# A change to a kernel

A Trainium2 kernel in raw Bass for eight cores. Each change is traced through the code before it is run; then its result is given, and at the end why.

## The inputs

From the reference program:

~~~python
kernel_name = 'mk_recurrent_d1_jaxref_1024_ae3cca'
def setup_inputs(seed: int = 0):
    np.random.seed(seed)
    _w = jnp.asarray
    def _L0_attn_setup():
        import jax, jax.numpy as jnp
        import numpy as np
        B_SZ, L, H, P = (4, 4096, 1024, 1024)
        R_MIN, R_MAX, MAX_PHASE = (0.0, 1.0, 6.28)
        key = jax.random.key(seed)
        ks = jax.random.split(key, 8)
        inputs = jax.random.normal(ks[0], (B_SZ, L, H), dtype=jnp.float32)
        u1 = jax.random.uniform(ks[1], (P,))
        nu = -0.5 * jnp.log(u1 * (R_MAX ** 2 - R_MIN ** 2) + R_MIN ** 2)
        nu_log = jnp.log(nu)
        u2 = jax.random.uniform(ks[2], (P,))
        theta_log = jnp.log(MAX_PHASE * u2)
        B_re = jax.random.normal(ks[3], (P, H)) * jnp.sqrt(0.5 / P)
        B_im = jax.random.normal(ks[4], (P, H)) * jnp.sqrt(0.5 / P)
        C_re = jax.random.normal(ks[5], (H, P)) * jnp.sqrt(1.0 / H)
        C_im = jax.random.normal(ks[6], (H, P)) * jnp.sqrt(1.0 / H)
        D = jax.random.normal(ks[7], (H,))
        diag_lambda = jnp.exp(-jnp.exp(nu_log) + 1j * jnp.exp(theta_log))
        gamma_log = jnp.log(jnp.sqrt(1.0 - jnp.abs(diag_lambda) ** 2))
        return {'inputs': inputs, 'nu_log': nu_log.astype(jnp.float32), 'theta_log': theta_log.astype(jnp.float32), 'B_re': B_re.astype(jnp.float32), 'B_im': B_im.astype(jnp.float32), 'C_re': C_re.astype(jnp.float32), 'C_im': C_im.astype(jnp.float32), 'D': D.astype(jnp.float32), 'gamma_log': gamma_log.astype(jnp.float32)}
    _L0_attn_in = _L0_attn_setup()
    def _L0_ffn_setup():
        import jax, jax.numpy as jnp
        import numpy as np
        HIDDEN = 1024
        INTER = 4096
        key = jax.random.key(seed)
        k1, k2, k3, k4, k5 = jax.random.split(key, 5)
        hidden_states = jax.random.normal(k1, (4, 2048, HIDDEN), dtype=jnp.float32)
        W1 = jax.random.normal(k2, (HIDDEN, INTER), dtype=jnp.float32) * (1.0 / np.sqrt(HIDDEN))
        b1 = jax.random.normal(k3, (INTER,), dtype=jnp.float32) * 0.02
        W2 = jax.random.normal(k4, (INTER, HIDDEN), dtype=jnp.float32) * (1.0 / np.sqrt(INTER))
        b2 = jax.random.normal(k5, (HIDDEN,), dtype=jnp.float32) * 0.02
        return {'hidden_states': hidden_states, 'W1': W1, 'b1': b1, 'W2': W2, 'b2': b2}
    _L0_ffn_in = _L0_ffn_setup()
    _d = {
        "L0_attn_inputs": _L0_attn_in["inputs"],
        "L0_attn_nu_log": _L0_attn_in["nu_log"],
        "L0_attn_theta_log": _L0_attn_in["theta_log"],
        "L0_attn_B_re": _L0_attn_in["B_re"],
        "L0_attn_B_im": _L0_attn_in["B_im"],
        "L0_attn_C_re": _L0_attn_in["C_re"],
        "L0_attn_C_im": _L0_attn_in["C_im"],
        "L0_attn_D": _L0_attn_in["D"],
        "L0_attn_gamma_log": _L0_attn_in["gamma_log"],
        "L0_ffn_W1": _L0_ffn_in["W1"],
        "L0_ffn_b1": _L0_ffn_in["b1"],
        "L0_ffn_W2": _L0_ffn_in["W2"],
        "L0_ffn_b2": _L0_ffn_in["b2"],
    }
    _x0 = _d["L0_attn_inputs"]
    _d["L0_attn_inputs"] = jax.random.normal(jax.random.fold_in(jax.random.key(seed), 1), (8, 8192, 1024), dtype=_x0.dtype)
    del _x0
    return _d
~~~

## The kernel

This version passes the check below. Parts that the changes do not touch are left out, as marked.

~~~python
import numpy as np
from contextlib import ExitStack
import concourse.bass as bass
import concourse.mybir as mybir
from concourse.bass_utils import run_bass_kernel_spmd
F32 = mybir.dt.float32
BF16 = mybir.dt.bfloat16
AF = mybir.ActivationFunctionType
ALU = mybir.AluOpType
H = 1024
I = 4096
T = 8192
N = 512
# ... lines 14 to 16 left out
TB = N // 128
EPS = 1e-5
# ... lines 19 to 21 left out
K0 = 2
# ... lines 23 to 25 left out
FIRST = (ORDER + [("W2", _i) for _i in range(4)] + [("C", 0), ("C", 1)]
         + [("W2", _i) for _i in range(4, 8)] + [("C", 2), ("C", 3)])
NCH = len(FIRST)
PLACE = {c: i for i, c in enumerate(FIRST)}
# ... lines 30 to 36 stand in the diff
N_ALL = len(STEPS)
INDEX = {c: n for n, c in enumerate(STEPS)}
SLOTS = 6
GATE_SLOT = 6
SLOT, BEFORE = [], []
_free, _last = [0, 1, 2, GATE_SLOT], {}
for _n in range(N_ALL):
    if _n == N_COPY:
# ... lines 45 to 51 stand in the diff
    BEFORE.append(_last.get(_s))
    _last[_s] = _n
CASTS, LOADS, KEEPS, ORIGS = [], [], [], []
for _n in range(N_ALL):
    _b = BEFORE[_n]
    _c, _l, _k, _o = (CASTS[_b], LOADS[_b], KEEPS[_b], ORIGS[_b]) if _b is not None else (0, 0, 0, 0)
    CASTS.append(_c + (_n < NCH))
# ... lines 59 to 65 stand in the diff
OUTS = [(0, 0, 0), (0, 0, 1), (1, 1, 0), (1, 1, 1), (1, 0, 0), (1, 0, 1), (0, 1, 0), (0, 1, 1)]
P0, P1, P2, P3 = (4, 5), (6, 7), (0, 1), (2, 3)
OUT_BANK = [P0[0], P0[1], P2[0], P2[1], P3[0], P3[1], P1[0], P1[1]]
def build_program():
    nc = bass.Bass("TRN2", target_bir_lowering=False)
    x_d = nc.dram_tensor("x", [T, H], F32, kind="ExternalInput")
    w_d = nc.dram_tensor("w", [NCH, 128, 4096], F32, kind="ExternalInput")
    par_d = nc.dram_tensor("par", [128, 56], F32, kind="ExternalInput")
    dv_d = nc.dram_tensor("Dv", [H], F32, kind="ExternalInput")
# ... lines 75 to 80 stand in the diff
        return es.enter_context(nc.sbuf_tensor(name, shape, dtype))
    def sem(name):
        return es.enter_context(nc.semaphore(name))
# ... lines 84 to 92 left out
    xt = [sb(f"xt{i}", [128, TB * H], F32) for i in range(2)]
# ... lines 94 to 104 left out
    lnp = sb("lnp", [128, 16], F32)
    lnf = sb("lnf", [128, 16], F32)
    gmv = sb("gmv", [128, 8], F32)
    ident = sb("ident", [128, 128], BF16)
    vv = [vx[:, 2 * i * N:2 * (i + 1) * N] for i in range(4)]
    xn = vx
# ... lines 111 to 114 left out
    slots = ring + [gg.bitcast(BF16)]
    xT_of = [xT, ring[3]]
    xsr_of = [xsr, ring[4]]
    xsi_of = [xsi, ring[5]]
    xn_first = [vx, ring[4]]
    PS = es.enter_context(nc.psum_tensor("PS", [128, 4096], F32))
    def bk(b, n=1):
        return PS[:, b * 512:(b + n) * 512]
    d_par = sem("d_par")
    d_rows = sem("d_rows")
    d_x0 = [sem(f"d_x0_{i}") for i in range(TB)]
    d_x = [sem(f"d_x{i}") for i in range(2)]
    d_cast = [sem(f"d_cast{i}") for i in range(SLOTS + 1)]
    d_w = [sem(f"d_w{i}") for i in range(SLOTS)]
    d_keep = [sem(f"d_keep{i}") for i in range(SLOTS + 1)]
    d_sum = [sem(f"d_sum{i}") for i in range(SLOTS)]
# ... lines 131 to 136 stand in the diff
    t_p2 = sem("t_p2")
# ... lines 138 to 145 left out
    a_vv = sem("a_vv")
    a_h1 = sem("a_h1")
    a_sqrt = sem("a_sqrt")
    a_norm = sem("a_norm")
# ... lines 150 to 156 left out
    v_eps = sem("v_eps")
    v_ln = sem("v_ln")
# ... lines 159 to 162 left out
    v_out = sem("v_out")
    v_m5 = sem("v_m5")
    v_s = sem("v_s")
    v_piece = sem("v_piece")
# ... lines 167 to 171 left out
    sdp = ab[:, 32:48]
# ... lines 173 to 179 stand in the diff
    def xt_half(k, h):
        return bass.AP(xt[k % 2], h * 512, [[TB * H, 128], [H, TB], [1, 512]])
    def consumed(n):
# ... lines 183 to 189 stand in the diff
                return (t_p2, 4 * (i // 4) + i % 4 + 1) if i % 4 < 3 else (t_w2, 2 * i + 2)
# ... lines 191 to 200 left out
        return {M1: (t_m1, 4 * kk + second + 2), M2: (end, 8 * k + 2),
                M5: (t_m5, 4 * kk + second + 2), M6: (t_m6, 4 * kk + second + 2),
                M7: (end, 8 * k + 4), M4: (end, 8 * k + 6),
# ... lines 204 to 217 stand in the diff
        if kind == "W2":
# ... lines 219 to 222 left out
    def blocks_in(n, loc, count):
        at, step = block_place(*STEPS[n][1:])
        return bass.AP(wt_d.ap().tensor, at + loc * step, [[4096, 128], [step, count], [1, 1024]])
    def fast_source(kind, i):
        if kind == "V2":
            at = 2 * LOC[PRODUCTS[i // 2]] + i % 2
            made_of = [("W2", 4 * g + 2 * (i % 2) + q) for g in range(2) for q in range(2)]
        else:
            at = 14 + LOC[PRODUCTS[i]]
            made_of = [("C", 2 * g + q) for g in range(2) for q in range(2)]
        return bass.AP(wt_d.ap().tensor, at * 128 * 4096, [[4096, 128], [1, 4096]]), made_of
    def piece_rows(t, j):
        g, s, tb = j // 8, (j % 8) // 4, j % 4
        return bass.AP(t.ap().tensor, (s * N + tb * 128) * H + g * 256,
                       [[H, 128], [512, 2], [1, 256]])
    def piece_tile(j):
        if j in (4, 5):
            return yy[:, (j - 4) * 512:(j - 3) * 512]
        if j < 8:
            return vxf[:, (j % 6) * 512:(j % 6 + 1) * 512]
        return xt[1][:, (j - 8) * 512:(j - 7) * 512]
    def halves(ap):
        return ap.rearrange("p (a b) -> p a b", a=2)
    def ended(k, bank):
        if k < K0:
            return 8 + bank + 1
# ... lines 249 to 255 stand in the diff
                if BEFORE[n] < NCH:
                    eng.wait_ge(*kept(BEFORE[n]))
        def keep(n):
            eng.wait_ge(*landed(n))
# ... lines 260 to 272 stand in the diff
            if kind in ("V2", "VC"):
                src, made_of = fast_source(kind, i)
                for c in made_of:
                    eng.wait_ge(*kept(INDEX[(0,) + c]))
            else:
                src = copy_of((kind, i))
                eng.wait_ge(*kept(INDEX[(0, kind, i)]))
            eng.dma_start(ring[SLOT[n]][:, :], src).then_inc(d_w[SLOT[n]], 16)
        for tb in range(TB):
            eng.dma_start(xt[0][:, tb * H:(tb + 1) * H],
                          bass.AP(x_d.ap().tensor, tb * 128 * H, [[H, 128], [1, H]])
                          ).then_inc(d_x0[tb], 16)
# ... lines 285 to 311 stand in the diff
                eng.dma_start(out_rows(k - 1, 0), xt_half(k - 1, 0)).then_inc(d_out[0], 16)
            if c == 7 and k > K0:
                eng.wait_ge(v_out, 8 * k)
                eng.dma_start(out_rows(k - 1, 1), xt_half(k - 1, 1)).then_inc(d_out[1], 16)
# ... lines 316 to 322 stand in the diff
                eng.dma_start(xt[(k + 1) % 2][:, :], x_rows(k + 1)
                              ).then_inc(d_x[(k + 1) % 2], 16)
        k = NSTEP - 1
        for j, (b, h, q) in enumerate(OUTS):
            tb = 2 * b + q
            eng.wait_ge(v_out, 8 * k + j + 1)
            eng.dma_start(bass.AP(out_d.ap().tensor, (k * N + tb * 128) * H + h * 512,
                                  [[H, 128], [1, 512]]),
                          xt[k % 2][:, tb * H + h * 512:tb * H + (h + 1) * 512]
                          ).then_inc(d_out[h], 16)
        eng.wait_ge(d_rows, 32)
# ... lines 334 to 340 stand in the diff
                eng.wait_ge(t_w1, 64)
# ... lines 342 to 381 stand in the diff
            eng.wait_ge(*landed(n))
            return slots[SLOT[n]]
        def transposes(k, c):
            b = xT_bank(k, c)
            src = xn_first[k] if k < K0 else xn
            if k >= K0:
                if c >= 2:
                    eng.wait_ge(a_xT, 8 * k + c - 1)
                else:
                    eng.wait_ge(v_c, ended(k - 1, b))
# ... lines 392 to 398 stand in the diff
                                  ident[:, :], start=True, stop=True)
            inst.then_inc(t_xT, 1)
        def bu_first():
# ... lines 402 to 404 left out
            for kc in range(CH):
                eng.wait_ge(a_xT, kc + 1)
                for comp in range(2):
                    inst = eng.matmul(bk(comp), w[:, comp * 1024 + kc * 128:
# ... lines 409 to 413 left out
            inst.then_inc(t_bu, 1)
        def bu_of(w, mi, p, right):
            for comp in range(2):
                for kc in range(CH):
                    o = mi * 2048 + comp * 1024 + kc * 128
                    inst = eng.matmul(bk(2 * (p % 2) + comp), w[:, o:o + 128],
                                      right[:, kc * N:(kc + 1) * N],
                                      start=(kc == 0), stop=(kc == CH - 1))
            inst.then_inc(t_bu, 1)
        def h1_of(w, ml, p, right):
            for kc in range(CH):
                o = ml * 1024 + kc * 128
                inst = eng.matmul(bk(4 + p % 4), w[:, o:o + 128],
                                  right[:, kc * N:(kc + 1) * N],
# ... lines 428 to 441 stand in the diff
                eng.wait_ge(a_h1, p - 3)
# ... lines 443 to 456 stand in the diff
            bu_pair(0, 1)
# ... lines 458 to 464 stand in the diff
                    for s in range(2):
                        for ml in range(4):
                            w1_pair(s, ch, ml)
            eng.wait_ge(a_vv, 16)
            eng.wait_ge(a_h1, 64)
# ... lines 470 to 472 left out
        def w2_pair(g):
            for q in range(4):
                w = chunk(0, "W2", 4 * g + q)
                for s in range(2):
                    for tb in range(TB):
                        b = 4 * s + tb
                        if q == 0 and g == 1:
# ... lines 480 to 486 stand in the diff
                if q < 3:
                    inst.then_inc(t_p2, 1)
        def cx_pair(g):
            if g == 0:
                eng.wait_ge(v_xs, 16)
            for q in range(2):
                w = chunk(0, "C", 2 * g + q)
                for s in range(2):
                    for tb in range(TB):
                        b = 4 * s + tb
                        if q == 0:
                            eng.wait_ge(v_f, 8 * g + b + 1)
# ... lines 499 to 505 stand in the diff
                            inst.then_inc(t_c, 1)
                        if (g, q, s) == (1, 1, 1):
                            if tb == 0:
                                eng.wait_ge(a_norm, TB * (K0 + 1))
                            transposes(K0, 2 * tb)
                            transposes(K0, 2 * tb + 1)
                if q == 0:
                    inst.then_inc(t_p2, 1)
        def bu(k, i):
            w = chunk(k, "B", i)
            for mi in range(2):
                m = 2 * i + mi
                if m >= 2:
                    eng.wait_ge(a_vv, 8 * k + m - 1)
# ... lines 520 to 522 left out
        def w1(k, i):
            w = chunk(k, "W1", i)
            for ml in range(4):
                mi = 4 * i + ml
                if mi >= 4:
                    eng.wait_ge(a_h1, 32 * k + mi - 3)
                else:
                    eng.wait_ge(v_c, ended(k - 1, 4 + mi))
# ... lines 531 to 537 left out
        def w2_fast(k):
            kk = k - K0
            def block(p, q, half, w, left, bank, start):
# ... lines 541 to 545 left out
                if half == 0 and q == 1:
                    inst.then_inc(t_vc, 1)
                return inst
            for half in range(2):
                w = chunk(k, "V2", 2 * M1 + half)
                for q in range(2):
                    eng.wait_ge(a_h1, 32 * k + 29 + q)
                    inst = block(M1, q, half, w, lambda j, q: a11(h1, 0, j, q), P0[q], True)
                    if half == 1:
                        inst.then_inc(t_m1, 1)
            for half in range(2):
                w = chunk(k, "V2", 2 * M2 + half)
                for q in range(2):
                    eng.wait_ge(a_h1, 32 * (k + 1))
# ... lines 560 to 652 left out
        eng.wait_ge(a_norm, TB)
# ... lines 654 to 682 left out
    def m5_view(q):
        return bass.AP(h1f, (24 + 4 * q) * 256 + 128, [[8192, 128], [256, 4], [1, 128]])
    def quarters(ap):
# ... lines 686 to 697 stand in the diff
                    eng.wait_ge(d_op[j], 16)
            for tb in range(TB):
                o = 8 * (k % 2) + tb
# ... lines 701 to 718 stand in the diff
            if k == K0 and c == 0:
                eng.wait_ge(v_out, 8)
# ... lines 721 to 725 left out
        def evict_vv(k, m):
            eng.wait_ge(t_bu, 8 * k + m + 1)
            if 8 * k + m >= 4:
                eng.wait_ge(v_u, 8 * k + m - 3)
            eng.activation(vv[m % 4], bk(2 * (m % 2), 2), AF.Identity,
                           scale=gam_t[:, m:m + 1]).then_inc(a_vv, 1)
        def evict_h1(k, mi):
            eng.wait_ge(t_w1, 32 * k + mi + 1)
            if k == K0 and mi == 16:
                eng.wait_ge(v_out, 16)
            if k > K0 and mi in (0, 4, 8, 12):
                eng.wait_ge(v_out, 8 * (k - 1) + {0: 3, 4: 4, 8: 7, 12: 8}[mi])
            eng.activation(h1[:, mi * N:(mi + 1) * N], bk(4 + mi % 4), AF.Relu,
                           bias=b1[:, mi:mi + 1]).then_inc(a_h1, 1)
        def evict_pair_vv(p):
            m = FIRST_BU[p][1]
            eng.wait_ge(t_bu, p + 1)
            if p >= 4:
                eng.wait_ge(v_u, p - 3)
            eng.activation(vv[p % 4], bk(2 * (p % 2), 2), AF.Identity,
                           scale=gam_t[:, m:m + 1]).then_inc(a_vv, 1)
        def evict_pair_h1(p):
            s, mi = FIRST_H1[p]
            eng.wait_ge(t_w1, p + 1)
            if s == 1:
                eng.wait_ge(a_norm, 2 * TB)
# ... lines 752 to 757 stand in the diff
            elif j < 6:
                eng.wait_ge(v_xs, 16)
            elif j < 8:
                eng.wait_ge(d_op[j - 6], 16)
            else:
                eng.wait_ge(t_w2, 16)
            eng.dma_start(halves(piece_tile(j)), piece_rows(x_d, j)).then_inc(d_xp[j % 8], 16)
# ... lines 765 to 768 left out
        def skip_pair(j):
            p = 8 * ((j % 8) // 4) + j % 4
            if j == 0:
                eng.wait_ge(v_xs, 16)
            if j >= 4:
                eng.wait_ge(v_out, j - 3)
            eng.wait_ge(d_xp[j % 8], 16 * (j // 8 + 1))
            eng.activation(pq[:, (j % 4) * 512:(j % 4 + 1) * 512], piece_tile(j), AF.Identity,
                           scale=lnf[:, p:p + 1], bias=lnf[:, p + 4:p + 5]).then_inc(a_d, 1)
        def first_pass():
            for c in range(CH):
# ... lines 780 to 817 stand in the diff
                gate_pair(j)
            for j in range(8, 16):
                load_piece(j)
# ... lines 821 to 829 left out
        def copy(src, dst):
            eng.activation(bk(dst), bk(src), AF.Identity).then_inc(a_cp, 1)
# ... lines 832 to 835 left out
        def skip_norm(k, j):
# ... lines 837 to 842 left out
            else:
                eng.wait_ge(v_out, 8 * k + j - 4 + 1)
# ... lines 845 to 847 left out
        def w2_fast(k):
            kk = k - K0
            eng.wait_ge(a_h1, 32 * (k + 1))
# ... lines 851 to 857 left out
            eng.wait_ge(a_vv, 8 * (k + 1))
# ... lines 859 to 873 left out
        def c_fast(k):
# ... lines 875 to 883 left out
            for q in range(2):
                eng.wait_ge(t_m5, 4 * kk + 2 + q + 1)
                eng.activation(m5_view(q), quarters(bk(P3[q])), AF.Identity).then_inc(a_m5, 1)
# ... lines 887 to 905 left out
# ... lines 906 to 919 stand in the diff
# ... lines 920 to 928 left out
    def vector_program(eng):
        count = {}
        def mark(inst, sem_=v_seq):
            count[sem_.name] = count.get(sem_.name, 0) + 1
            inst.then_inc(sem_, 1)
            return sem_, count[sem_.name]
        def view(t, off, dims):
            return bass.AP(t, off, dims)
        def mv(tb):
            return gmv[:, 2 * tb:2 * tb + 2]
        def ln_stats(k):
            eng.wait_ge(*x_landed(k))
            for tb in range(TB):
                for j in range(2):
                    done = mark(eng.bn_stats(st[:, tb * 12 + 6 * j:tb * 12 + 6 * j + 6],
                                             xt[k % 2][:, tb * H + 512 * j:tb * H + 512 * j + 512]))
            o = 8 * (k % 2)
            eng.wait_ge(*done)
# ... lines 947 to 978 stand in the diff
            rnd = tiny8[:, :]
            eng.wait_ge(a_tab, 4)
            t = mark(eng.tensor_scalar(rnd, th, 1.0 / TWO_PI, None, ALU.mult))
# ... lines 982 to 1037 left out
        def state(m, p, xr, xi):
# ... lines 1039 to 1046 left out
            eng.wait_ge(a_vv, p + 1)
# ... lines 1048 to 1065 left out
            mark(eng.scalar_tensor_tensor(carry[:, 2 * m:2 * m + 2], e, c512[:, m:m + 1], tiny[:, :],
# ... lines 1067 to 1073 stand in the diff
            mark(eng.tensor_tensor(xr[:, m * N:(m + 1) * N], P1[:, 0:N], P2[:, 0:N], ALU.subtract))
# ... lines 1075 to 1079 left out
        def skip_pair(j):
            d = pq[:, (j % 4) * 512:(j % 4 + 1) * 512]
            if j == 0:
                eng.wait_ge(d_rows, 32)
            eng.wait_ge(a_d, j + 1)
            t = mark(eng.tensor_tensor(halves(d), halves(d), row_half(d_rep, j), ALU.mult))
            eng.wait_ge(*t)
        def gate_pair(j):
            if j == 0:
                eng.wait_ge(*kept(max(n for n in range(NCH) if SLOT[n] == GATE_SLOT)))
# ... lines 1090 to 1092 left out
        def combine_pair(j):
# ... lines 1094 to 1099 left out
            t = mark(eng.tensor_tensor(d, d, gate_tile(j), ALU.mult))
            eng.wait_ge(*t)
# ... lines 1102 to 1110 stand in the diff
            eng.wait_ge(*t)
            t = mark(eng.tensor_tensor(b22, b22, b11, ALU.subtract))
            eng.wait_ge(*t)
            mark(eng.tensor_tensor(b21, b21, b22, ALU.subtract), v_piece)
        def tiles(t, row, off, n):
            return view(t, off, [[row, 128], [N, n], [1, 128]])
        def h_sums_early(k):
            eng.wait_ge(a_h1, 32 * (k + 1))
# ... lines 1119 to 1209 left out
        def gate_view(j):
# ... lines 1211 to 1228 stand in the diff
            sums(16)
# ... lines 1230 to 1252 left out
        def step_end_fast(k):
# ... lines 1254 to 1287 left out
            combine_fast(k, 6)
# ... lines 1289 to 1303 stand in the diff
            for m in range(CH):
# ... lines 1305 to 1314 left out
def lay_out(B_re, B_im, C_re, C_im, W1, W2):
# ... lines 1316 to 1324 stand in the diff
           L0_attn_B_im, L0_attn_C_re, L0_attn_C_im, L0_attn_D,
           L0_attn_gamma_log, L0_ffn_W1, L0_ffn_b1, L0_ffn_W2, L0_ffn_b2):
    def f32(a):
        return np.ascontiguousarray(np.asarray(a, dtype=np.float32))
    x = f32(L0_attn_inputs)
    columns = [f32(a).reshape(-1, 128).T for a in
# ... lines 1331 to 1345 left out
~~~

## The check

Each version is built for the chip and then run in the instruction-level simulator with its race detector on. The run must end, and the outputs must be finite and agree with the reference within bounds. A version can fail by a data race, a semaphore race, a deadlock, NaN or inf, wrong values, a read of memory that it has not written, or a refusal by the build. The simulator fills memory that was never written with NaN and refuses most reads of bytes that still belong to an earlier tile.

## Change 1, to the kernel above

~~~diff
--- before.py
+++ after.py
@@ -30,7 +30,7 @@
 N_COPY = len(ORDER)
 PRODUCTS = ["b11", "b21", "t1", "t2", "t3", "t4", "b22"]
 M1, M2, M5, M6, M7, M4, M3 = range(7)
-LOC = {"b11": 0, "b21": 1, "b22": 2, "t1": 3, "t4": 4, "t3": 5, "t2": 6}
+LOC = {"b11": 0, "b21": 1, "b22": 2, "t1": 3, "t4": 4, "t2": 5, "t3": 6}
 FAST_ORDER = ORDER + [("V2", _i) for _i in range(14)] + [("VC", _i) for _i in range(7)]
 STEPS = [(0, kind, i) for kind, i in FIRST] + [(k, kind, i) for k in range(K0, NSTEP)
                                                for kind, i in FAST_ORDER]
@@ -45,7 +45,7 @@
         _free.remove(GATE_SLOT)
         _free.append(3)
     if _n == NCH:
-        _free += [4, 5]
+        _free[3:3] = [4, 5]
     _s = _free.pop(0)
     _free.append(_s)
     SLOT.append(_s)
@@ -59,7 +59,9 @@
     LOADS.append(_l + (_n >= NCH))
     KEEPS.append(_k + (_n < N_COPY))
     ORIGS.append(_o + (N_COPY <= _n < NCH))
-FIRST_BU = [(s, 2 * i + mi) for i in range(4) for s in range(2) for mi in range(2)]
+PRE_FROM = NCH - 4
+FIRST_BU = ([(s, m) for s in range(2) for m in range(4)]
+            + [(s, 2 * i + mi) for i in range(2, 4) for s in range(2) for mi in range(2)])
 FIRST_W1 = ([(0, 0), (0, 1), (1, 0), (1, 1)]
             + [(s, ch) for ch in range(2, 8) for s in range(2)])
 FIRST_H1 = [(s, 4 * ch + ml) for s, ch in FIRST_W1 for ml in range(4)]
@@ -75,6 +77,7 @@
     b2_d = nc.dram_tensor("b2", [H], F32, kind="ExternalInput")
     out_d = nc.dram_tensor("out", [T, H], F32, kind="ExternalOutput")
     wb_d = nc.dram_tensor("wb", [N_COPY, 128, 4096], BF16, kind="Internal")
+    pre_d = nc.dram_tensor("pre", [4, 128, 1024], BF16, kind="Internal")
     wt_d = nc.dram_tensor("wt", [21, 128, 4096], BF16, kind="Internal")
     es = ExitStack()
     def sb(name, shape, dtype):
@@ -131,6 +134,9 @@
     d_orig = [sem(f"d_orig{i}") for i in range(SLOTS)]
     d_xp = [sem(f"d_xp{i}") for i in range(8)]
     d_op = [sem(f"d_op{i}") for i in range(8)]
+    d_x1 = [sem(f"d_x1_{i}") for i in range(TB)]
+    d_oq = [sem(f"d_oq{i}") for i in range(8)]
+    d_pre = [sem(f"d_pre{i}") for i in range(4)]
     d_out = [sem(f"d_out{i}") for i in range(2)]
     t_bu = sem("t_bu")
     t_w1 = sem("t_w1")
@@ -173,7 +179,7 @@
     def x_rows(k):
         return bass.AP(x_d.ap().tensor, k * N * H, [[H, 128], [128 * H, TB], [1, H]])
     def x_landed(k):
-        return d_x[k % 2], 16 * ((k + 1) // 2)
+        return d_x[k % 2], 16 * (k // 2)
     def out_rows(k, h):
         return bass.AP(out_d.ap().tensor, k * N * H + h * 512,
                        [[H, 128], [128 * H, TB], [1, 512]])
@@ -183,7 +189,7 @@
         k, kind, i = STEPS[n]
         if n < NCH:
             if kind == "B":
-                return t_bu, 4 * i + 4
+                return t_bu, 6 + 2 * i if i < 2 else 4 * i + 4
             if kind == "W1":
                 return t_w1, 12 + 4 * i if i < 2 else 8 * i + 8
             if kind == "W2":
@@ -204,14 +210,14 @@
                 M3: (end, 8 * k + 8)}[i // 2 if kind == "V2" else i]
     def landed(n):
         if n < NCH:
-            return d_cast[SLOT[n]], 16 * CASTS[n]
+            return d_cast[SLOT[n]], 16 * CASTS[n] + 16 * (n >= PRE_FROM)
         return d_w[SLOT[n]], 16 * LOADS[n]
     def kept(n):
         if n >= N_COPY:
             return d_sum[SLOT[n]], 16 * ORIGS[n]
         return d_keep[SLOT[n]], 16 * KEEPS[n]
     def orig_kept(n):
-        return d_orig[SLOT[n]], 32 * ORIGS[n]
+        return d_orig[SLOT[n]], 16 * ORIGS[n]
     def copy_of(c):
         return bass.AP(wb_d.ap().tensor, PLACE[c] * 128 * 4096, [[4096, 128], [1, 4096]])
     def block_place(kind, i):
@@ -249,7 +255,7 @@
         return 8 * k + OUT_BANK.index(bank) + 1
     def sync_program(eng):
         def slot_free(n):
-            if n == NCH + 4:
+            if n == NCH + 3:
                 eng.wait_ge(t_c, 16)
             if BEFORE[n] is not None:
                 eng.wait_ge(*consumed(BEFORE[n]))
@@ -260,13 +266,12 @@
             eng.dma_start(copy_of(STEPS[n][1:]), slots[SLOT[n]][:, :]).then_inc(d_keep[SLOT[n]], 16)
         def keep_blocks(n):
             eng.wait_ge(*landed(n))
-            eng.dma_start(blocks_in(n, 0, 2), slots[SLOT[n]][:, 0:2048].rearrange(
-                "p (a b) -> p a b", a=2)).then_inc(d_orig[SLOT[n]], 16)
-            eng.dma_start(blocks_in(n, 2, 1), slots[SLOT[n]][:, 3072:4096].rearrange(
-                "p (a b) -> p a b", a=1)).then_inc(d_orig[SLOT[n]], 16)
-        def store_piece(j):
-            eng.wait_ge(v_out, j + 1)
-            eng.dma_start(piece_rows(out_d, j), halves(piece_tile(j))).then_inc(d_op[j % 8], 16)
+            eng.dma_start(blocks_in(n, 0, 3), slots[SLOT[n]][:, 0:3072].rearrange(
+                "p (a b) -> p a b", a=3)).then_inc(d_orig[SLOT[n]], 16)
+        def keep_sums(n):
+            eng.wait_ge(v_piece, n - N_COPY + 1)
+            eng.dma_start(blocks_in(n, 3, 4), slots[SLOT[n]][:, :].rearrange(
+                "p (a b) -> p a b", a=4)).then_inc(d_sum[SLOT[n]], 16)
         def load(n):
             k, kind, i = STEPS[n]
             slot_free(n)
@@ -285,27 +290,40 @@
             if tb == 0:
                 eng.dma_start(par[:, :], par_d.ap()).then_inc(d_par, 16)
         eng.wait_ge(*landed(0))
-        eng.dma_start(xt[1][:, :], x_rows(1)).then_inc(d_x[1], 16)
-        eng.wait_ge(d_x[1], 16)
+        for tb in range(TB):
+            eng.dma_start(xt[1][:, tb * H:(tb + 1) * H],
+                          bass.AP(x_d.ap().tensor, (N + tb * 128) * H, [[H, 128], [1, H]])
+                          ).then_inc(d_x1[tb], 16)
+        eng.wait_ge(*landed(3))
         for n in range(N_COPY):
             keep(n)
-        for n in range(N_COPY, 19):
+        for n in range(N_COPY, N_COPY + 4):
             keep_blocks(n)
-        for j in range(8):
-            store_piece(j)
-        keep_blocks(19)
-        keep_blocks(20)
+        keep_sums(12)
+        keep_sums(13)
+        keep_blocks(16)
+        keep_sums(14)
+        keep_blocks(17)
+        for n in (15, 16):
+            keep_sums(n)
+            keep_blocks(n + 3)
+        keep_sums(17)
+        keep_sums(18)
         eng.wait_ge(t_p2, 6)
         eng.dma_start(xt[0][:, :], x_rows(2)).then_inc(d_x[0], 16)
-        keep_blocks(21)
-        keep_blocks(22)
-        keep_blocks(23)
-        for n in range(NCH, N_ALL):
+        keep_sums(19)
+        keep_sums(20)
+        keep_sums(21)
+        load(24)
+        load(25)
+        keep_sums(22)
+        load(26)
+        load(27)
+        load(28)
+        keep_sums(23)
+        for n in range(NCH + 5, N_ALL):
             k, kind, i = STEPS[n]
             c = n - INDEX[(k, "B", 0)]
-            if n == NCH + 2:
-                for j in range(8, 16):
-                    store_piece(j)
             load(n)
             if c == 6 and k > K0:
                 eng.wait_ge(v_out, 8 * (k - 1) + 6)
@@ -316,7 +334,7 @@
             if c == 9 and k < NSTEP - 1:
                 if k == K0:
                     for j in range(8):
-                        eng.wait_ge(d_op[j], 32)
+                        eng.wait_ge(d_oq[j], 16)
                 else:
                     for h in range(2):
                         eng.wait_ge(d_out[h], 16 * (k - K0))
@@ -334,7 +352,8 @@
         for h in range(2):
             eng.wait_ge(d_out[h], 16 * (NSTEP - 1 - K0 + TB))
         for j in range(8):
-            eng.wait_ge(d_op[j], 32)
+            eng.wait_ge(d_op[j], 16)
+            eng.wait_ge(d_oq[j], 16)
     def gpsimd_program(eng):
         def cast(n):
             if n == N_COPY + 3:
@@ -342,40 +361,58 @@
             if BEFORE[n] is not None:
                 eng.wait_ge(*consumed(BEFORE[n]))
                 eng.wait_ge(*kept(BEFORE[n]))
+            if n >= PRE_FROM:
+                i = n - PRE_FROM
+                eng.wait_ge(d_pre[i], 32)
+                eng.dma_start(slots[SLOT[n]][:, 0:3072].rearrange("p (a b) -> p a b", a=3),
+                              blocks_in(n, 0, 3)).then_inc(d_cast[SLOT[n]], 16)
+                eng.dma_start(slots[SLOT[n]][:, 3072:4096],
+                              bass.AP(pre_d.ap().tensor, i * 128 * 1024, [[1024, 128], [1, 1024]])
+                              ).then_inc(d_cast[SLOT[n]], 16)
+                return
             eng.dma_start(slots[SLOT[n]][:, :],
                           bass.AP(w_d.ap().tensor, PLACE[STEPS[n][1:]] * 128 * 4096,
                                   [[4096, 128], [1, 4096]])
                           ).then_inc(d_cast[SLOT[n]], 16)
-        def keep_sums(n):
-            eng.wait_ge(v_piece, n - N_COPY + 1)
-            eng.dma_start(blocks_in(n, 3, 4), slots[SLOT[n]][:, :].rearrange(
-                "p (a b) -> p a b", a=4)).then_inc(d_sum[SLOT[n]], 16)
+        def pre_cast(n):
+            i = n - PRE_FROM
+            at = n * 128 * 4096
+            eng.dma_start(blocks_in(n, 0, 3), bass.AP(w_d.ap().tensor, at,
+                                                      [[4096, 128], [1024, 3], [1, 1024]])
+                          ).then_inc(d_pre[i], 16)
+            eng.dma_start(bass.AP(pre_d.ap().tensor, i * 128 * 1024, [[1024, 128], [1, 1024]]),
+                          bass.AP(w_d.ap().tensor, at + 3072, [[4096, 128], [1, 1024]])
+                          ).then_inc(d_pre[i], 16)
+        def store_piece(j):
+            eng.wait_ge(v_out, j + 1)
+            eng.dma_start(piece_rows(out_d, j), halves(piece_tile(j))).then_inc(d_oq[j % 8], 16)
         eng.memset(pq[:, 0:128], 1.0).then_inc(p_id, 1)
         eng.wait_ge(p_id, 1)
         eng.affine_select(pq[:, 128:256], pq[:, 0:128], [[1, 128]], ALU.is_equal, 0.0,
                           base=0, channel_multiplier=-1).then_inc(p_id, 1)
         eng.wait_ge(d_x0[1], 16)
-        for n in range(16):
-            if n == 2:
-                eng.wait_ge(d_x[1], 16)
+        for n in range(NCH):
+            if n == 3:
+                eng.wait_ge(d_x1[TB - 1], 16)
             cast(n)
+            if n in (4, 6, 8, 10):
+                pre_cast(PRE_FROM + n // 2 - 2)
             if n == 8:
                 for dst, src in ((d_rep, dv_d), (b2_rep, b2_d)):
                     eng.dma_start(dst[:, :], bass.AP(src.ap().tensor, 0, [[0, 128], [1, H]])
                                   ).then_inc(d_rows, 16)
-        for n in range(12, 20):
-            keep_sums(n)
-            cast(n + 4)
-        for n in range(20, 24):
-            keep_sums(n)
+        for j in range(8, 16):
+            store_piece(j)
     def xT_bank(k, c):
         if k > K0:
             return P0[c % 2]
         if k == K0:
             return P2[c % 2]
-        return c % 4 + (4 if k == 0 else 0)
+        return c % 4 + 4
     def columns(w, j):
         return bass.AP(w, j * 256, [[4096, 128], [2048, 2], [1, 256]])
+    def first_columns(w, j):
+        return bass.AP(w, j * 256, [[4096, 128], [3072 if j < 4 else 1024, 2], [1, 256]])
     def tensor_program(eng):
         def chunk(k, kind, i):
             n = INDEX[(k, kind, i)]
@@ -392,7 +429,7 @@
             elif c >= 4:
                 eng.wait_ge(a_xT, 8 * k + c - 3)
             elif k == 1:
-                eng.wait_ge(a_vv, 2)
+                eng.wait_ge(a_h1, 5 + c)
             for tb in range(TB):
                 inst = eng.matmul(bk(b)[:, tb * 128:(tb + 1) * 128],
                                   src[:, tb * H + c * 128:tb * H + (c + 1) * 128],
@@ -428,14 +465,14 @@
                                   start=(kc == 0), stop=(kc == CH - 1))
             inst.then_inc(t_w1, 1)
         def bu_pair(i, s):
-            w = chunk(0, "B", i)
             for mi in range(2):
-                p = 4 * i + 2 * s + mi
-                if p == 0:
-                    continue
-                if p >= 2:
-                    eng.wait_ge(a_vv, p - 1)
-                bu_of(w, mi, p, xT_of[s])
+                bu_one(s, 2 * i + mi)
+        def bu_one(s, m):
+            p = FIRST_BU.index((s, m))
+            w = chunk(0, "B", m // 2)
+            if p >= 2:
+                eng.wait_ge(a_vv, p - 1)
+            bu_of(w, m % 2, p, xT_of[s])
         def w1_pair(s, i, ml):
             p = FIRST_H1.index((s, 4 * i + ml))
             if p >= 4:
@@ -443,14 +480,15 @@
             h1_of(chunk(0, "W1", i), ml, p, xT_of[s])
         def first_pass():
             bu_first()
-            bu_pair(0, 0)
+            bu_one(0, 1)
             for i in range(2):
                 for ml in range(4):
-                    if (i, ml) == (1, 3):
-                        eng.wait_ge(a_norm, 2 * TB)
-                        for c in range(4):
-                            transposes(1, c)
                     w1_pair(0, i, ml)
+            bu_one(0, 2)
+            eng.wait_ge(a_norm, 2 * TB)
+            for c in range(4):
+                transposes(1, c)
+            bu_one(0, 3)
             for c in range(4, CH):
                 transposes(1, c)
             eng.wait_ge(a_xT, 16)
@@ -458,7 +496,12 @@
             for i in range(2):
                 for ml in range(4):
                     w1_pair(1, i, ml)
-            for i in range(1, 4):
+            bu_pair(1, 1)
+            for ch in (2, 3):
+                for s in range(2):
+                    for ml in range(4):
+                        w1_pair(s, ch, ml)
+            for i in range(2, 4):
                 bu_pair(i, 0)
                 bu_pair(i, 1)
                 for ch in (2 * i, 2 * i + 1):
@@ -480,7 +523,7 @@
                             eng.wait_ge(v_c, b + 1)
                         for j in range(8):
                             inst = eng.matmul(bk(b), h1_tile(s, 4 * q + j % 4 + 16 * (j // 4), tb),
-                                              columns(w, j), start=(q == 0 and j == 0),
+                                              first_columns(w, j), start=(q == 0 and j == 0),
                                               stop=(q == 3 and j == 7), skip_group_check=True)
                         if q == 3:
                             inst.then_inc(t_w2, 1)
@@ -499,7 +542,7 @@
                         for j in range(8):
                             xs = (xsr_of if j < 4 else xsi_of)[s]
                             o = (4 * q + j % 4) * N + tb * 128
-                            inst = eng.matmul(bk(b), xs[:, o:o + 128], columns(w, j),
+                            inst = eng.matmul(bk(b), xs[:, o:o + 128], first_columns(w, j),
                                               start=(q == 0 and j == 0),
                                               stop=(q == 1 and j == 7), skip_group_check=True)
                         if q == 1:
@@ -686,12 +729,11 @@
         return ap.rearrange("p (a b) -> p a b", a=4)
     def scalar_program(eng):
         def ln_root(k):
-            eng.wait_ge(v_eps, k + TB)
-            t = lnf if k < K0 else lnp
-            eng.activation(t[:, 8 * (k % 2):8 * (k % 2) + 4], t[:, 8 * (k % 2):8 * (k % 2) + 4],
-                           AF.Sqrt).then_inc(a_sqrt, 1)
+            o = 8 * (k % 2)
+            eng.wait_ge(v_eps, k - K0 + 1 + 2 * TB)
+            eng.activation(lnp[:, o:o + 4], lnp[:, o:o + 4], AF.Sqrt).then_inc(a_sqrt, 1)
         def norm(k):
-            eng.wait_ge(v_ln, k + TB)
+            eng.wait_ge(v_ln, k - K0 + 1 + 2 * TB)
             eng.wait_ge(v_u, 8 * k)
             if k == K0:
                 for j in (2, 3, 6, 7):
@@ -701,18 +743,15 @@
                 eng.activation(xn[:, tb * H:(tb + 1) * H], xt[k % 2][:, tb * H:(tb + 1) * H],
                                AF.Identity, scale=lnp[:, o:o + 1], bias=lnp[:, o + 4:o + 5]
                                ).then_inc(a_norm, 1)
-        def second_norm(tb):
-            eng.wait_ge(v_ln, 1 + TB)
-            eng.activation(xn_first[1][:, tb * H:(tb + 1) * H], xt[1][:, tb * H:(tb + 1) * H],
-                           AF.Identity, scale=lnf[:, 8 + tb:9 + tb], bias=lnf[:, 12 + tb:13 + tb]
-                           ).then_inc(a_norm, 1)
-        def first_root(tb):
-            eng.wait_ge(v_eps, tb + 1)
-            eng.activation(lnf[:, tb:tb + 1], lnf[:, tb:tb + 1], AF.Sqrt).then_inc(a_sqrt, 1)
-        def first_norm(tb):
-            eng.wait_ge(v_ln, tb + 1)
-            eng.activation(xn[:, tb * H:(tb + 1) * H], xt[0][:, tb * H:(tb + 1) * H],
-                           AF.Identity, scale=lnf[:, tb:tb + 1], bias=lnf[:, tb + 4:tb + 5]
+        def first_root(s, tb):
+            o = 8 * s + tb
+            eng.wait_ge(v_eps, s * TB + tb + 1)
+            eng.activation(lnf[:, o:o + 1], lnf[:, o:o + 1], AF.Sqrt).then_inc(a_sqrt, 1)
+        def first_norm(s, tb):
+            o = 8 * s + tb
+            eng.wait_ge(v_ln, s * TB + tb + 1)
+            eng.activation(xn_first[s][:, tb * H:(tb + 1) * H], xt[s][:, tb * H:(tb + 1) * H],
+                           AF.Identity, scale=lnf[:, o:o + 1], bias=lnf[:, o + 4:o + 5]
                            ).then_inc(a_norm, 1)
         def evict_xT(k, c):
             eng.wait_ge(t_xT, 8 * k + c + 1)
@@ -752,6 +791,9 @@
             t, o = h1_columns(s, mi)
             eng.activation(t[:, o:o + N], bk(4 + p % 4), AF.Relu,
                            bias=b1[:, mi:mi + 1]).then_inc(a_h1, 1)
+        def store_piece(j):
+            eng.wait_ge(v_out, j + 1)
+            eng.dma_start(piece_rows(out_d, j), halves(piece_tile(j))).then_inc(d_op[j % 8], 16)
         def load_piece(j):
             if j < 4:
                 eng.wait_ge(v_u, 16)
@@ -780,38 +822,49 @@
                 evict_xT(0, c)
             evict_pair_vv(0)
             evict_pair_vv(1)
-            for p in range(6):
+            for p in range(4):
                 evict_pair_h1(p)
-            ln_root(1)
-            second_norm(0)
-            second_norm(1)
-            evict_pair_h1(6)
-            second_norm(2)
-            second_norm(3)
+            for tb in range(TB):
+                evict_pair_h1(4 + tb)
+                first_root(1, tb)
+                if tb:
+                    first_norm(1, tb - 1)
+            evict_pair_vv(2)
+            first_norm(1, TB - 1)
             for c in range(4):
                 evict_xT(1, c)
-            evict_pair_h1(7)
+            evict_pair_vv(3)
             for c in range(4, CH):
                 evict_xT(1, c)
-            for i in range(4):
+            evict_pair_vv(4)
+            evict_pair_vv(5)
+            for p in range(8, 16):
+                evict_pair_h1(p)
+            evict_pair_vv(6)
+            evict_pair_vv(7)
+            for p in range(16, 32):
+                evict_pair_h1(p)
+            for i in range(2, 4):
                 for p in range(4 * i, 4 * i + 4):
-                    if p >= 2:
-                        evict_pair_vv(p)
+                    evict_pair_vv(p)
                 for p in range(16 * i, 16 * i + 16):
-                    if p >= 8:
-                        evict_pair_h1(p)
+                    evict_pair_h1(p)
             for j in range(6):
                 load_piece(j)
             for j in range(4):
                 skip_pair(j)
             for j in range(8):
                 gate_pair(j)
-            skip_pair(4)
-            skip_pair(5)
-            load_piece(6)
-            load_piece(7)
-            skip_pair(6)
-            skip_pair(7)
+            for j in range(2):
+                store_piece(j)
+                skip_pair(4 + j)
+            for j in range(2):
+                load_piece(6 + j)
+            for j in range(2, 4):
+                store_piece(j)
+                skip_pair(4 + j)
+            for j in range(4, 8):
+                store_piece(j)
             ln_root(K0)
             norm(K0)
             for j in range(8, 16):
@@ -906,14 +959,14 @@
         eng.activation(r_tab, nu, AF.Exp, scale=-1.0).then_inc(a_tab, 1)
         eng.activation(gam_t, gam, AF.Exp).then_inc(a_tab, 1)
         eng.activation(th, th, AF.Exp).then_inc(a_tab, 1)
-        first_root(0)
-        first_root(1)
-        first_norm(0)
-        first_root(2)
-        first_norm(1)
-        first_root(3)
-        first_norm(2)
-        first_norm(3)
+        first_root(0, 0)
+        first_root(0, 1)
+        first_norm(0, 0)
+        first_root(0, 2)
+        first_norm(0, 1)
+        first_root(0, 3)
+        first_norm(0, 2)
+        first_norm(0, 3)
         eng.wait_ge(v_tab, 3)
         eng.activation(lad[:, 8:16], ab[:, 48:56], AF.Sin).then_inc(a_tab, 1)
         eng.activation(lad[:, 0:8], ab[:, 56:64], AF.Sin).then_inc(a_tab, 1)
@@ -947,32 +1000,31 @@
             for tb in range(TB):
                 agg = mark(eng.bn_aggr(mv(tb), st[:, tb * 12:tb * 12 + 12]))
             eng.wait_ge(*agg)
-            mark(eng.tensor_scalar((lnf if k < K0 else lnp)[:, o:o + 4],
-                                   view(gmv, 1, [[8, 128], [2, 4]]), EPS, None, ALU.add), v_eps)
+            mark(eng.tensor_scalar(lnp[:, o:o + 4], view(gmv, 1, [[8, 128], [2, 4]]), EPS, None, ALU.add), v_eps)
         def ln_finish(k):
             o = 8 * (k % 2)
-            p = lnf if k < K0 else lnp
-            eng.wait_ge(a_sqrt, k + TB)
-            t = mark(eng.reciprocal(p[:, o:o + 4], p[:, o:o + 4]))
-            eng.wait_ge(*t)
-            mark(eng.scalar_tensor_tensor(p[:, o + 4:o + 8], view(gmv, 0, [[8, 128], [2, 4]]),
-                                          -1.0, p[:, o:o + 4], ALU.mult, ALU.mult), v_ln)
-        def first_stats(tb):
-            eng.wait_ge(d_x0[tb], 16)
+            eng.wait_ge(a_sqrt, k - K0 + 1 + 2 * TB)
+            t = mark(eng.reciprocal(lnp[:, o:o + 4], lnp[:, o:o + 4]))
+            eng.wait_ge(*t)
+            mark(eng.scalar_tensor_tensor(lnp[:, o + 4:o + 8], view(gmv, 0, [[8, 128], [2, 4]]),
+                                          -1.0, lnp[:, o:o + 4], ALU.mult, ALU.mult), v_ln)
+        def first_stats(s, tb):
+            eng.wait_ge((d_x0, d_x1)[s][tb], 16)
             for j in range(2):
                 t = mark(eng.bn_stats(st[:, tb * 12 + 6 * j:tb * 12 + 6 * j + 6],
-                                      xt[0][:, tb * H + 512 * j:tb * H + 512 * j + 512]))
+                                      xt[s][:, tb * H + 512 * j:tb * H + 512 * j + 512]))
             eng.wait_ge(*t)
             t = mark(eng.bn_aggr(mv(tb), st[:, tb * 12:tb * 12 + 12]))
             eng.wait_ge(*t)
-            mark(eng.tensor_scalar(lnf[:, tb:tb + 1], gmv[:, 2 * tb + 1:2 * tb + 2], EPS, None,
-                                   ALU.add), v_eps)
-        def first_finish(tb):
-            eng.wait_ge(a_sqrt, tb + 1)
-            t = mark(eng.reciprocal(lnf[:, tb:tb + 1], lnf[:, tb:tb + 1]))
-            eng.wait_ge(*t)
-            mark(eng.scalar_tensor_tensor(lnf[:, tb + 4:tb + 5], gmv[:, 2 * tb:2 * tb + 1],
-                                          -1.0, lnf[:, tb:tb + 1], ALU.mult, ALU.mult), v_ln)
+            mark(eng.tensor_scalar(lnf[:, 8 * s + tb:8 * s + tb + 1],
+                                   gmv[:, 2 * tb + 1:2 * tb + 2], EPS, None, ALU.add), v_eps)
+        def first_finish(s, tb):
+            o = 8 * s + tb
+            eng.wait_ge(a_sqrt, s * TB + tb + 1)
+            t = mark(eng.reciprocal(lnf[:, o:o + 1], lnf[:, o:o + 1]))
+            eng.wait_ge(*t)
+            mark(eng.scalar_tensor_tensor(lnf[:, o + 4:o + 5], gmv[:, 2 * tb:2 * tb + 1],
+                                          -1.0, lnf[:, o:o + 1], ALU.mult, ALU.mult), v_ln)
         def angles():
             wrap = ab[:, 48:56]
             cw = ab[:, 56:64]
@@ -1067,7 +1119,7 @@
                                           ALU.mult, ALU.add))
             q = mark(eng.tensor_tensor(p2, ys, ss, ALU.mult))
             eng.wait_ge(*q)
-            if p == 2:
+            if p == 4:
                 eng.wait_ge(t_xT, 16)
             if p >= 16 and m == 0:
                 eng.wait_ge(t_c, p)
@@ -1102,9 +1154,10 @@
             t = mark(eng.tensor_tensor(x, x, d, ALU.add), v_out)
             eng.wait_ge(*t)
         def sums(n):
-            b11, b21, b12, b22 = [slots[SLOT[n]][:, j * 1024:(j + 1) * 1024] for j in range(4)]
+            b11, b21, b22, b12 = [slots[SLOT[n]][:, j * 1024:(j + 1) * 1024] for j in range(4)]
             eng.wait_ge(*consumed(n))
-            eng.wait_ge(*orig_kept(n))
+            if n < PRE_FROM:
+                eng.wait_ge(*orig_kept(n))
             t = mark(eng.tensor_tensor(b11, b12, b11, ALU.subtract))
             eng.wait_ge(*t)
             t = mark(eng.tensor_tensor(b12, b22, b12, ALU.subtract))
@@ -1211,18 +1264,21 @@
             g = gg_fast(j)
             return g if OUTS[j][1] == 1 else quarters(g)
         def first_pass():
-            ln_stats(1)
             tables_high(0)
-            ln_finish(1)
+            first_stats(1, 0)
+            for tb in range(1, TB):
+                first_stats(1, tb)
+                first_finish(1, tb - 1)
+            first_finish(1, TB - 1)
             for p, (s, m) in enumerate(FIRST_BU):
                 state(m, p, xsr_of[s], xsi_of[s])
                 if p == 1:
                     tables_high(4)
             sums(12)
             sums(13)
-            sums(14)
             for j in range(4):
                 skip_pair(j)
+            sums(14)
             for j in range(8):
                 gate_pair(j)
             sums(15)
@@ -1289,15 +1345,15 @@
             combine_fast(k, 7)
         eng.wait_ge(p_id, 2)
         mark(eng.tensor_copy(ident[:, :], pq[:, 128:256]), v_tab)
-        first_stats(0)
-        first_stats(1)
-        first_finish(0)
-        first_stats(2)
-        first_finish(1)
-        first_stats(3)
-        first_finish(2)
+        first_stats(0, 0)
+        first_stats(0, 1)
+        first_finish(0, 0)
+        first_stats(0, 2)
+        first_finish(0, 1)
+        first_stats(0, 3)
+        first_finish(0, 2)
         angles()
-        first_finish(3)
+        first_finish(0, 3)
         tables()
         first_pass()
         for k in range(K0, NSTEP):
@@ -1316,9 +1372,11 @@
     b = np.stack([B_re, B_im]).reshape(2, 4, 2, 128, 8, 128).transpose(1, 5, 2, 0, 4, 3)
     b = b.reshape(4, 128, 4096)
     w1 = W1.reshape(8, 128, 8, 4, 128).transpose(2, 1, 3, 0, 4).reshape(8, 128, 4096)
-    w2 = W2.reshape(2, 4, 4, 128, 2, 2, 256).transpose(5, 1, 3, 4, 0, 2, 6).reshape(8, 128, 4096)
+    w2 = W2.reshape(2, 4, 4, 128, 2, 2, 256).transpose(5, 1, 3, 4, 0, 2, 6)
+    w2 = np.ascontiguousarray(w2).reshape(8, 128, 4, 1024)[:, :, [0, 1, 3, 2]].reshape(8, 128, 4096)
     c = np.stack([C_re, C_im]).reshape(2, 2, 2, 256, 2, 4, 128)
-    c = c.transpose(2, 4, 6, 1, 0, 5, 3).reshape(4, 128, 4096)
+    c = np.ascontiguousarray(c.transpose(2, 4, 6, 1, 0, 5, 3)).reshape(4, 128, 4, 1024)
+    c = c[:, :, [0, 1, 3, 2]].reshape(4, 128, 4096)
     of = {"B": b, "W1": w1, "W2": w2, "C": c}
     return np.ascontiguousarray(np.stack([of[kind][i] for kind, i in FIRST]))
 def kernel(L0_attn_inputs, L0_attn_nu_log, L0_attn_theta_log, L0_attn_B_re,
~~~

### Trace

1. Hunks in order.
- `LOC`: t2 and t3 swap.
- `_free[3:3] = [4, 5]`: slot order from n=24.
- `PRE_FROM`, `FIRST_BU`: new Bu order.
- `pre_d`; semaphores `d_x1`, `d_oq`, `d_pre`.
- `x_landed`, `consumed`, `landed`, `orig_kept`: new thresholds.
- `slot_free`: the t_c wait moves to NCH+3.
- Sync: `keep_blocks` is one DMA, `keep_sums` moves in, stores leave.
- GpSimd: `pre_cast`, split cast for n≥20, stores 8..15.
- `xT_bank` uses banks 4..7; `first_columns`.
- Tensor, scalar and vector first-pass orders; per-tile statistics for x1.
- `sums` and `lay_out`: blocks 2 and 3 swap.

2. Does the block swap hold together? `[0, 1, 3, 2]` gives b11, b21, b22, b12. For j<4, `first_columns` takes block 0 and, at step 3072, block 3 (b12). For j≥4 it starts at 1024 and steps 1024, so b21 and b22. The largest element is 768+3072+255=4095. `keep_blocks` stores 0:3072 to locs 0,1,2 = b11,b21,b22, as LOC says. After `sums`, position 2 holds what b22 became (old loc 6, t2), and now goes to 5; position 3 goes to 6. `"t2": 5, "t3": 6` agrees.

3. Slots. Twelve pops from [0,1,2,6] leave that order; n=12 makes it [0,1,2,3], so 12..23 cycle 0,1,2,3. At 24 the list is [0,1,2,4,5,3]: 24→0, 25→1, 26→2, 27→4, 28→5, 29→3. Ring[4] and ring[5] hold xsr/xsi of s=1, read until t_c 16; `if n == NCH + 3` covers 27 and, being earlier on the same queue, 28. Slot 3 (n=29) waits on chunk 23 through BEFORE.

4. Semaphore totals. Slot 0 casts are n=0,4,8,12,16,20: 5×16 + 32 = 112, and `16 * CASTS[n] + 16` = 96+16 = 112. The two halves share a semaphore, but only the full count is awaited. The Trainium skill's DMA page warns that DMAs in flight on one semaphore fill each other's partial counts; 112 needs both complete, and cast 20 starts only after kept(16), so the wait for 80 is past. `d_pre[i], 32` likewise needs both DMAs. d_orig: one increment for each of 12..19, ORIGS 1 or 2, 16 or 32. d_sum reaches 48 for n=20.

5. Is precast data ordered before reading? `pre_cast` runs at n=4,6,8,10 for 20..23, with source offset n·128·4096 equal to PLACE. The slot load waits d_pre 32. Later V2 loads wait kept: sums follow consumed, which follows landed, which follows d_pre. Thus locs 0..2 are ordered transitively. The casts are issued by GpSimd, the queue the skill's DMA page requires for a dtype change. `sums` skips orig_kept for n≥20; nothing reads those slots out to locs 0..2, so no write-after-read is lost.

6. Bu indices. p0..3=(0,0..3), p4..7=(1,0..3). B0 is last used at p5, count 6; B1 at p7, count 8; these match `6 + 2 * i`. B2 is 12 and B3 16. Tensor order: p0, p1, W1 chunks 0 and 1 for s=0, p2, p3, then p4, p5, W1 for s=1, p6, p7. Each increments t_bu in p order. The order needs B0, W1_0, W1_1 and B1 resident together; ORDER is left out, but `wait_ge(*landed(3))` and four initial slots fit that set.

7. PSUM. Transposes of x1 now use banks 4..7. Bank 4+c was last written by h1 p=4+c; `eng.wait_ge(a_h1, 5 + c)` awaits its eviction. c≥4 waits a_xT for c-4. h1 p=8 returns to bank 4 after `a_xT, 16`. p2 in banks 0,1 waits a_vv 1; p3 waits a_vv 2. No uncovered reuse there.

8. Does the scalar order deadlock? After h1 4..7 with roots and norms, it runs vv2, norm(1,3), xT c0..3, vv3, xT c4..7. Tensor issues p2 before waiting a_norm 8, so vv2 can run; p3 follows four transposes, so xT 0..3 can run before vv3. vv4 needs v_u 1 from vector. Vector's `first_finish(1, tb-1)` needs a_sqrt 4+tb, from a root already issued after h1 p=3+tb; none of that needs a vector state. The next trip, root(1,1) needs v_eps 6, which vector gives before finish(1,0). The cycle does not form.

9. ring[4] is xn of x1 and then xsr of s=1. The first s=1 state is p=4, and `if p == 4: eng.wait_ge(t_xT, 16)` matches. vv[p%4] reuse still waits v_u p-3.

10. Counts for k≥2: eight first roots precede, so k=2 waits 9 on v_eps, a_sqrt and v_ln. d_x[1] no longer carries x1, so k=3 awaits 16·1, and k=2 d_x[0] at 16. Correct.

11. Stores. Pieces 0..7 post d_op on scalar, 8..15 d_oq on GpSimd. load 6 and 7 wait d_op[0], d_op[1], whose stores precede. store_piece(2) waits v_out 3, which skip_pair(6) needed anyway. xt[1] reload waits all d_oq. The final waits cover both sets. Any omitted wait on d_op at 32 cannot be seen.

12. Could store_piece(7), needing v_out 8 ahead of `ln_root(K0)`, block vector? x2 is loaded only after t_p2 6; the visible w2_pair(1) gate `v_c, b + 1` needs vector past its eight PSUM reads for that count. So K0 statistics come with or after the last combine, consistent with the norm's existing wait on d_op[7].

13. Sync chain. keep_blocks(16) needs cast 16, which needs keep_sums(12), earlier. keep_blocks(17) needs 13; 18 needs 14; 19 needs 15: all earlier. Loads 24, 25 follow keep_sums 20, 21; load 26 follows 22; load 29 follows 23. x2 now follows keep_sums(18), so vector must run sums(18) before waiting for x2. That order is in lines left out; chunk 18 is consumed at t_p2 5, before 6, so the natural order fits.

14. No printed line gives a fault. The riskiest new accesses are the precast blocks read back from DRAM, closed by `eng.wait_ge(d_pre[i], 32)`, and the bank 4..7 transposes, closed by `a_h1, 5 + c`. The residue is a hang by the unseen vector order around sums(18). The forecast is a pass.

Verdict before the run: it passes the check (chance of passing: 82 in 100).

### Result

The version passed the check. It also gave the right result on a Trainium2 chip.

## Why change 1 passed

A near version failed with a semaphore race:

~~~text
SemaphoreRace: SP (I-153) increments semaphore 104:d_x0_2 from 16 to 32 and is not ordered after DVE (I-5638)'s wait for it >= 16, which can be met by SP (I-148) (incremented it to 16) and also by this update: on hardware the wait may pass after either.
~~~

From that version to this one:

~~~diff
--- before.py
+++ after.py
@@ -135,4 +135,5 @@
     d_xp = [sem(f"d_xp{i}") for i in range(8)]
     d_op = [sem(f"d_op{i}") for i in range(8)]
+    d_x1 = [sem(f"d_x1_{i}") for i in range(TB)]
     d_oq = [sem(f"d_oq{i}") for i in range(8)]
     d_pre = [sem(f"d_pre{i}") for i in range(4)]
@@ -293,5 +294,5 @@
             eng.dma_start(xt[1][:, tb * H:(tb + 1) * H],
                           bass.AP(x_d.ap().tensor, (N + tb * 128) * H, [[H, 128], [1, H]])
-                          ).then_inc(d_x0[tb], 16)
+                          ).then_inc(d_x1[tb], 16)
         eng.wait_ge(*landed(3))
         for n in range(N_COPY):
@@ -393,5 +394,5 @@
         for n in range(NCH):
             if n == 3:
-                eng.wait_ge(d_x0[TB - 1], 32)
+                eng.wait_ge(d_x1[TB - 1], 16)
             cast(n)
             if n in (4, 6, 8, 10):
@@ -860,7 +861,7 @@
             for j in range(2):
                 load_piece(6 + j)
-                store_piece(2 + j)
-            for j in range(2):
-                skip_pair(6 + j)
+            for j in range(2, 4):
+                store_piece(j)
+                skip_pair(4 + j)
             for j in range(4, 8):
                 store_piece(j)
@@ -1009,5 +1010,5 @@
                                           -1.0, lnp[:, o:o + 4], ALU.mult, ALU.mult), v_ln)
         def first_stats(s, tb):
-            eng.wait_ge(d_x0[tb], 16 * (s + 1))
+            eng.wait_ge((d_x0, d_x1)[s][tb], 16)
             for j in range(2):
                 t = mark(eng.bn_stats(st[:, tb * 12 + 6 * j:tb * 12 + 6 * j + 6],
~~~

The spot that the near version breaks is the arrival count of the loads of x0 and x1. Both loads are on SP. Between them stands only `eng.wait_ge(*landed(0))`, which proves cast 0 landed. Cast 0 follows `eng.wait_ge(d_x0[1], 16)` on GpSimd, so it proves nothing about tile 2 of x0 or about how far DVE has come.

The near version reused `d_x0[tb]` for the x1 load, and DVE waited `16 * (s + 1)`. Its message names this: SP I-153 takes `d_x0_2` from 16 to 32, unordered after DVE I-5638's wait for 16, which I-148 or I-153 may meet.

Here the x1 load has `.then_inc(d_x1[tb], 16)`, and `eng.wait_ge((d_x0, d_x1)[s][tb], 16)` reads it. Each of these semaphores receives one increment of 16, so one DMA alone can meet each wait. GpSimd's wait moved to `d_x1[TB - 1]` accordingly. The diff between the two versions also reorders `store_piece` and `skip_pair` in the scalar program; those lines touch neither `d_x0` nor `d_x1`, so they are no part of this fault.

The rule is the message's: where one DMA's increment already meets a wait, a further DMA's increment that could also meet it, because both may be in flight at once, must be ordered after that wait. The Trainium skill's DMA page gives the same reason for hardware, since two DMAs in flight on one semaphore can fill each other's count; it asks for one semaphore per in-flight slot. The near version on a chip: not run.

The trace in hindsight. The forecast was right. Step 14 rested it on steps 5 and 7, the precast blocks behind `d_pre` and the bank reuse, with a hang as the doubt left over. 

The risk the near version shows was not tested. Step 1 lists `d_x1`, and step 10 says `d_x[1]` no longer carries x1, but no step asks who increments `d_x0[tb]` and `d_x1[tb]`.

Step 13 leaned on left-out vector lines for when the K0 statistics and sums(18) run. The pass on simulator and chip settles that hang doubt, and step 11's doubt about an unseen wait on `d_op` at 32.

To carry over. When one DMA load is split into per-tile loads with their own semaphores, check that a second load does not, while the first may be in flight, reuse a semaphore whose earlier wait on another engine nothing orders before its issue.
